# Sync-queue work order at the end of a diagonal block in a hand-synchronised pairwise bilinear kernel

A Trainium2 kernel in raw Bass, reviewed for correctness before it was run.

## The reference

~~~python
import numpy as np
import jax
import jax.numpy as jnp
def _softmax(x, axis=-1):
    return jax.nn.softmax(x, axis=axis)
def _gelu(x):
    return jax.nn.gelu(x, approximate=True)
def _silu(x):
    return jax.nn.silu(x)
def _sigmoid(x):
    return jax.nn.sigmoid(x)
def _layernorm(x, axis=-1, eps=1e-05):
    m = jnp.mean(x, axis=axis, keepdims=True)
    v = jnp.var(x, axis=axis, keepdims=True)
    return (x - m) / jnp.sqrt(v + eps)
def _scatter_add(tgt, idx, src, axis=0):
    return tgt.at[idx].add(src)
def _segment_sum(src, seg, n):
    return jax.ops.segment_sum(src, seg, n)
kernel_name = 'mk_rec_standalone_d1_rec_r8_e64205'
def setup_inputs(seed: int=0):
    np.random.seed(seed)
    _w = jnp.asarray
    def _rec_inputs():
        import jax
        import jax.numpy as jnp
        _rk = jax.random.key(seed)
        r_inputs = -0.000718957 + 1.00057 * jax.random.normal(jax.random.fold_in(_rk, 1), (2048, 40, 64), jnp.float32)
        return r_inputs
    r_inputs = _rec_inputs()
    def _L0_rec_setup():
        import jax, jax.numpy as jnp
        import numpy as np
        B, N, E = (1024, 40, 64)
        P = N * (N - 1) // 2
        def _pair_indices(n):
            row, col = ([], [])
            for i in range(n - 1):
                for j in range(i + 1, n):
                    row.append(i)
                    col.append(j)
            return (np.asarray(row), np.asarray(col))
        key = jax.random.key(seed)
        k1, k2 = jax.random.split(key)
        inputs = jax.random.normal(k1, (B, N, E), dtype=jnp.float32)
        std = float(np.sqrt(2.0 / (E + E)))
        param = jax.random.normal(k2, (E, P, E), dtype=jnp.float32) * std
        return {'inputs': inputs, 'param': param}
    _L0_rec_all = _L0_rec_setup()
    _L0_rec_in = {k: v for k, v in _L0_rec_all.items() if k in ('param',)}
    del _L0_rec_all
    return {'r_inputs': r_inputs, 'L0_rec_param': _L0_rec_in['param']}
def reference(r_inputs, L0_rec_param):
    import jax
    import jax.numpy as jnp
    def _L0_rec_ref(inputs, param):
        import jax, jax.numpy as jnp
        import numpy as np
        B, N, E = (1024, 40, 64)
        P = N * (N - 1) // 2
        def _pair_indices(n):
            row, col = ([], [])
            for i in range(n - 1):
                for j in range(i + 1, n):
                    row.append(i)
                    col.append(j)
            return (np.asarray(row), np.asarray(col))
        n = inputs.shape[1]
        rowidx, colidx = _pair_indices(n)
        p = inputs[:, rowidx]
        q = inputs[:, colidx]
        out = jnp.einsum('bie,fie,bif->bi', p, param, q)
        return out[:, None, :]
    y = _L0_rec_ref(r_inputs, L0_rec_param)
    return y
_drawn_inputs = setup_inputs
def setup_inputs(seed=0):
    import zlib
    import numpy as np
    out = dict(_drawn_inputs(seed))
    spreads = {}
    factors = {}
    for name, (base, spread) in spreads.items():
        noise = np.random.default_rng([zlib.crc32(name.encode()), seed]).standard_normal(out[name].shape)
        drawn = base * np.exp(spread * noise) if base else spread * noise
        out[name] = jnp.asarray(drawn.astype(out[name].dtype))
    for name, factor in factors.items():
        out[name] = (out[name] * factor).astype(out[name].dtype)
    return out
~~~

## The kernel before

This version deadlocked:

~~~text
DeadlockException: Deadlock detected!
simulate(): machine quiescent with 25 timeline(s) still parked — deadlock:
  core 0 I-2555: parked on DeviceAcquire { device: Engine { engine: PE, component: WAIT_STAGE }, role: OTHER, parts: DeviceParts { mask: 65535, mode: 0 } }
  core 0 I-2555: parked on SemWait { wait: SyncWait { sync_type: semaphore, id: 105, ant_name: Some("turn_out"), wait_mode: sem_ge_imm, wait_value: Some(71), wait_reg: None }, receive_overhead_ns: 29 }
  core 0 I-2556: parked on DeviceAcquire { device: Engine { engine: PE, component: WAIT_STAGE }, role: OTHER, parts: DeviceParts { mask: 65535, mode: 0 } }
  core 0 I-2557: parked on DeviceAcquire { device: Engine { engine: PE, component: WAIT_STAGE }, role: OTHER, parts: DeviceParts { mask: 65535, mode: 0 } }
  core 0 I-2558: parked on DeviceAcquire { device: Engine { engine: PE, component: WAIT_STAGE }, role: OTHER, parts: DeviceParts { mask: 65535, mode: 0 } }
  core 0 I-2561: parked on DeviceAcquire { device: Engine { engine: PE, component: WAIT_STAGE }, role: OTHER, parts: DeviceParts { mask: 65535, mode: 0 } }
  core 0 I-5936: parked on SemWait { wait: SyncWait { sync_type: semaphore, id: 128, ant_name: Some("t_ready"), wait_mode: sem_ge_imm, wait_value: Some(388), wait_reg: None }, receive_overhead_ns: 7 }
  core 0 I-5938: parked on DeviceAcquire { device: Engine { engine: DVE, component: WAIT_STAGE }, role: OTHER, parts: DeviceParts { mask: 65535, mode: 0 } }
[cut]
~~~

~~~python
from contextlib import ExitStack
import concourse.bass as bass
from concourse import mybir
from concourse.alu_op_type import AluOpType as ALU
F32 = mybir.dt.float32
F32R = mybir.dt.float32r
ACT = mybir.ActivationFunctionType
P = 128
BLK = 8
NJ = BLK // 2
BANK = 512
HALF = 1024
NC = HALF // BANK
LAST = [(2, 6), (3, 7)]
RECT = ([(j, d) for j in range(NJ) for d in range(2)]
        + [(j, d) for j in range(NJ) for d in range(2, BLK) if (j, d) not in LAST] + LAST)
DIAG = [(0, 1), (0, 2), (0, 3), (0, 4), (0, 5), (0, 6), (0, 7), (1, 4), (1, 3), (1, 6), (1, 5), (1, 7),
        (2, 5), (2, 7)] + LAST
def last_use(units, what, value):
    return max([s for s, u in enumerate(units) if u[what] == value], default=-1)
def build(nc, x, w, out):
    B, N, E = x.shape
    NPAIR = w.shape[1]
    assert E * 2 == P and N % BLK == 0 and B % HALF == 0 and NPAIR == N * (N - 1) // 2
    ROWS = N // BLK
    HALVES = B // HALF
    WJ = BLK * 2 * E
    ND = 3
    NG = -(-NPAIR // P)
    def pair(n, m):
        return n * (2 * N - n - 1) // 2 + m - n - 1
    UR, UD = len(RECT), len(DIAG)
    def row_of(half, mb):
        return half * ROWS + ROWS - 1 - mb
    def first_block(half, mb):
        return half * ROWS * (ROWS + 1) // 2 + sum(r + 1 for r in range(mb + 1, ROWS))
    def first_unit(half, mb):
        return sum(first_unit_rows(r) for _ in range(half) for r in range(ROWS)) + sum(
            first_unit_rows(r) for r in range(mb + 1, ROWS))
    def first_unit_rows(r):
        return r * UR + UD
    NK = first_block(HALVES, ROWS - 1)
    tasks, slot_tasks = [], {}
    def add_tasks(place, new):
        for i, t in new:
            slot_tasks.setdefault((place, i), []).append(len(tasks))
            tasks.append(t)
    def x_tasks(xb, half):
        return [("x", xb, half, c, j) for c in range(NC) for j in range(NJ)]
    low = {g: min(m // BLK for n in range(N) for m in range(n + 1, N) if pair(n, m) // P == g) for g in range(NG)}
    def done_groups(half, mb):
        return [(g, half) for g in sorted(low, reverse=True) if low[g] == mb]
    add_tasks("start", [(0, t) for t in x_tasks(ROWS - 1, 0) + x_tasks(ROWS - 2, 0)])
    for half in range(HALVES):
        new = [t for xb in (range(ROWS - 3, -1, -1) if half == 0 else [0]) for t in x_tasks(xb, half)]
        pace = min(1.0, len(new) / (UR - 3)) if half == 0 else 1.0
        add_tasks(("first", half), [(2 + int(i / pace), t) for i, t in enumerate(new)])
        done = done_groups(half - 1, 1) + done_groups(half - 1, 0) if half else []
        for at, (g, h) in zip((15, UR - 3), done):
            add_tasks(("first", half), [(at + c, ("out", g, h, c, 0)) for c in range(NC)])
        for mb in range(ROWS - 1, -1, -1):
            new = x_tasks(mb + 1, half + 1) if mb + 1 < ROWS and half + 1 < HALVES else []
            add_tasks(("diag", half, mb), [(i + 1, t) for i, t in enumerate(new)])
            if mb == ROWS - 1:
                groups = done[2:]
            elif mb > 0 or half == HALVES - 1:
                groups = done_groups(half, mb + 1)[:1]
            else:
                groups = []
            for at, (g, h) in zip((UD - 5,) if len(groups) < 2 else (2, UD - 3), groups):
                add_tasks(("diag", half, mb), [(at + c, ("out", g, h, c, 0)) for c in range(NC)])
    end_groups = done_groups(HALVES - 1, 1)[1:] + done_groups(HALVES - 1, 0)
    add_tasks("end", [(0, ("out", g, h, c, 0)) for g, h in end_groups for c in range(NC)])
    assert sorted(t[1:3] for t in tasks if t[0] == "out" and t[3]) == [(g, h) for g in range(NG) for h in range(HALVES)]
    task_no = {t: i for i, t in enumerate(tasks)}
    out_order = [(t[1], t[2]) for t in tasks if t[0] == "out" and t[3] == 0]
    x_order = [(t[1], t[2]) for t in tasks if t[0] == "x" and t[3:] == (0, 0)]
    def segments(g):
        runs = []
        for n in range(N):
            a, b = max(pair(n, n + 1), g * P), min(pair(n, n + 1) + N - 1 - n, (g + 1) * P)
            if a < b:
                runs.append((a - g * P, n, n + 1 + a - pair(n, n + 1), b - a))
        return runs
    def width(g):
        return min(P, NPAIR - g * P)
    with ExitStack() as ctx:
        def sb(name, shape, dt=F32):
            return ctx.enter_context(nc.sbuf_tensor(name, shape, dt))
        def sem(name):
            return ctx.enter_context(nc.semaphore(name))
        xT = sb("xT", [P, (N // 2) * HALF])
        stack = sb("stack", [P, BLK, HALF], F32R)
        w_raw = sb("w_raw", [P, 2, WJ])
        w_hi = sb("w_hi", [P, NJ, WJ], F32R)
        w_lo = sb("w_lo", [P, NJ, WJ], F32R)
        x_part = sb("x_part", [P, ND, HALF], F32R)
        x_nat = sb("x_nat", [P, NC, BANK // P, BLK * E])
        prod = sb("prod", [P, 4, HALF])
        o_blk = sb("o_blk", [P, BANK])
        o_pair = sb("o_pair", [P, HALF])
        o_nat = sb("o_nat", [P, HALF // P, P])
        ident = sb("ident", [P, P])
        pick = sb("pick", [P, 64])
        psT = ctx.enter_context(nc.psum_tensor("psT", [P, 3, NC * BANK], F32))
        psO = ctx.enter_context(nc.psum_tensor("psO", [P, BANK], F32))
        psX = ctx.enter_context(nc.psum_tensor("psX", [P, BANK], F32))
        N_START = len(slot_tasks["start", 0])
        def turn_bank(t):
            return psT[:, t % 6 // 2, t % 2 * BANK:(t % 2 + 1) * BANK] if t < N_START else psX[:, :]
        def turn_before(t):
            return t - 6 if t < N_START else t - 1 if t > N_START else -1
        scratch = nc.dram_tensor("scratch", [N, N, B], F32, kind="Internal").ap()
        const_zero = sem("const_zero")
        const_ready = sem("const_ready")
        x_nat_ready = [sem(f"x_nat_ready{c}") for c in range(NC)]
        turned = sem("turned")
        turn_out = sem("turn_out")
        x_hi_ready = sem("x_hi_ready")
        x_lo_ready = sem("x_lo_ready")
        stack_hi_ready = [sem(f"stack_hi_ready{dm}") for dm in range(BLK)]
        stack_lo_ready = [sem(f"stack_lo_ready{dm}") for dm in range(BLK)]
        w_raw_ready = [sem(f"w_raw_ready{i}") for i in range(2)]
        w_hi_ready = sem("w_hi_ready")
        w_ready = sem("w_ready")
        t_ready = sem("t_ready")
        prod_ready = sem("prod_ready")
        sums_ready = sem("sums_ready")
        sums_out = sem("sums_out")
        scratch_ready = sem("scratch_ready")
        o_pair_ready = [sem(f"o_pair_ready{i}") for i in range(3)]
        stored = sem("stored")
        def pair_slot(o):
            n = max(0, o - (len(out_order) - 3))
            return [o_pair[:, :], x_part[:, 0, :].bitcast(F32), x_part[:, 1, :].bitcast(F32)][n], o_pair_ready[n]
        def o_pair_loads(o):
            mine = range(o + 1) if o < len(out_order) - 2 else [o]
            return 16 * sum(len(segments(out_order[i][0])) for i in mine)
        NITEM = 2 * (BLK // 2)
        def part(row, item):
            return x_part[:, (NITEM * row + item) % ND, :]
        def wait_part_free(eng, row, item):
            r, i = divmod(NITEM * row + item - ND, NITEM)
            if r >= 0:
                for dm in (i // 2 * 2, i // 2 * 2 + 1):
                    eng.wait_ge((stack_lo_ready if i % 2 else stack_hi_ready)[dm], 16 * (r + 1))
                if i % 2 == 0:
                    eng.wait_ge(x_lo_ready, BLK // 2 * r + i // 2 + 1)
        def x_pair(half, mb, p):
            return xT[:, (NJ * mb + p) * HALF:(NJ * mb + p + 1) * HALF]
        block = ctx.enter_context(nc.Block())
        def rect_blocks(eng, half, mb):
            k, u, start = first_block(half, mb), first_unit(half, mb), 0
            if mb == ROWS - 1:
                yield k, u, mb - 1, True
                start = 1
            if mb - start == 1:
                yield k + start, u + start * UR, mb - 1 - start, False
            elif mb > start:
                with eng.Fori(start, mb) as i:
                    yield k + i, u + i * UR, i * -1 + (mb - 1), False
        rect_slots = [s % 3 for s in range(UR)]
        diag_slots = {True: [(s + 2) % 3 for s in range(UD)], False: [s % 3 for s in range(UD)]}
        def tail(slots):
            return {v: max(s for s in range(len(slots)) if slots[s] == v) - len(slots) for v in range(3)}
        either_tail = {v: max(tail(rect_slots)[v], tail(diag_slots[True])[v]) for v in range(3)}
        @block.tensor
        def _(pe):
            def turn(t):
                kind, a, half, c, j = tasks[t]
                if turn_before(t) >= 0:
                    pe.wait_ge(turn_out, turn_before(t) + 1)
                if kind == "x":
                    if j == 0:
                        pe.wait_ge(x_nat_ready[c], 16 * (x_order.index((a, half)) + 1))
                    for q in range(4):
                        mm = pe.transpose(turn_bank(t)[:, q * P:(q + 1) * P], x_nat[:, c, q, j * P:(j + 1) * P], ident[:, :])
                else:
                    o, n = out_order.index((a, half)), width(a)
                    if c == 0:
                        pe.wait_ge(pair_slot(o)[1], o_pair_loads(o))
                    for q in range(4):
                        b0 = c * BANK + q * P
                        mm = pe.transpose(turn_bank(t)[:, q * n:(q + 1) * n], pair_slot(o)[0][0:n, b0:b0 + P], ident[0:n, 0:n])
                mm.then_inc(turned, 1)
            def sum_group(units, first_pos, seen, last):
                for s in (first_pos, first_pos + 1):
                    j, dm = units[s]
                    for c in range(NC):
                        q = 2 * (dm % 2) + c
                        r = 8 * j + dm // 2
                        mm = pe.matmul(psO[32 * q:32 * q + 32, :], pick[:, 32 - r:64 - r],
                                       prod[:, s % 4, c * BANK:(c + 1) * BANK],
                                       start=q not in seen, stop=last and s == first_pos + 1 or last and dm % 2 == 0)
                        seen.add(q)
                if last:
                    mm.then_inc(sums_ready, 1)
            def one_block(units, k, u, slots, before, place, row, head):
                seen = set()
                for s, (j, dm) in enumerate(units):
                    if all(v[0] != j for v in units[:s]):
                        pe.wait_ge(w_ready, k * NJ + (j + 1))
                    if all(v[1] != dm for v in units[:s]):
                        pe.wait_ge(stack_hi_ready[dm], 16 * (row + 1))
                        pe.wait_ge(stack_lo_ready[dm], 16 * (row + 1))
                    last = max([v for v in range(s) if slots[v] == slots[s]], default=None)
                    if last is None and before is not None:
                        last = before[slots[s]]
                    if last is not None:
                        pe.wait_ge(prod_ready, u + (last + 1))
                    elif s < 3:
                        pe.wait_ge(turn_out, N_START)
                    for c in range(NC):
                        t = psT[:, slots[s], c * BANK:(c + 1) * BANK]
                        xs = stack[:, dm, c * BANK:(c + 1) * BANK]
                        pe.matmul(t, w_hi[:, j, dm * P:(dm + 1) * P], xs, start=True, stop=False)
                        mm = pe.matmul(t, w_lo[:, j, dm * P:(dm + 1) * P], xs, start=False, stop=True)
                    mm.then_inc(t_ready, 1)
                    if s % 2 == 1:
                        if s > 1:
                            pe.wait_ge(prod_ready, u + (s - 1))
                            if s == 3 and not head:
                                pe.wait_ge(sums_out, k)
                            sum_group(units, s - 3, seen, False)
                        elif not head:
                            pe.wait_ge(prod_ready, u)
                            sum_group(RECT, UR - 2, {0, 1, 2, 3}, True)
                    for t in slot_tasks.get((place, s), []):
                        turn(t)
            pe.wait_ge(const_ready, 4)
            for t in slot_tasks["start", 0]:
                turn(t)
            for half in range(HALVES):
                for mb in range(ROWS - 1, -1, -1):
                    row = row_of(half, mb)
                    for k, u, nb, peeled in rect_blocks(pe, half, mb):
                        head = peeled and half == 0
                        before = None if head else tail(diag_slots[False]) if peeled else either_tail
                        one_block(RECT, k, u, rect_slots, before, ("first", half) if peeled else None, row, head)
                    one_block(DIAG, first_block(half, mb) + mb, first_unit(half, mb) + mb * UR, diag_slots[mb > 0],
                              tail(rect_slots if mb > 0 else diag_slots[True]), ("diag", half, mb), row, False)
            pe.wait_ge(prod_ready, first_unit(HALVES, ROWS - 1))
            sum_group(RECT, UR - 2, {0, 1, 2, 3}, True)
            for t in slot_tasks["end", 0]:
                turn(t)
        @block.vector
        def _(dve):
            dve.memset(ident[:, :], 0.0).then_inc(const_zero, 1)
            dve.memset(pick[:, :], 0.0).then_inc(const_zero, 1)
            dve.wait_ge(const_zero, 2)
            dve.memset(pick[0:64, 32:33], 1.0).then_inc(const_ready, 1)
            dve.memset(pick[64:128, 36:37], 1.0).then_inc(const_ready, 1)
            def one_block(units, slots, u, nb):
                at = [(nb * NJ + j) * HALF for j in range(NJ)]
                if not isinstance(nb, int):
                    at = [dve.snap(a) for a in at]
                for s, (j, dm) in enumerate(units):
                    dve.wait_ge(t_ready, u + (s + 1))
                    dve.tensor_tensor(prod[:, s % 4, :], psT[:, slots[s], :],
                                      xT[:, bass.ds(at[j], HALF)], ALU.mult).then_inc(prod_ready, 1)
            for p in range(BLK // 2):
                dve.wait_ge(x_hi_ready, p + 1)
                wait_part_free(dve, 0, 2 * p + 1)
                dve.tensor_tensor(part(0, 2 * p + 1), x_pair(0, ROWS - 1, p), part(0, 2 * p).bitcast(F32),
                                  ALU.subtract).then_inc(x_lo_ready, 1)
            for half in range(HALVES):
                for mb in range(ROWS - 1, -1, -1):
                    for k, u, nb, peeled in rect_blocks(dve, half, mb):
                        xb = ROWS - 2 if peeled else 0
                        dve.wait_ge(turn_out, task_no["x", xb, half, NC - 1, NJ - 1] + 1)
                        one_block(RECT, rect_slots, u, nb)
                    one_block(DIAG, diag_slots[mb > 0], first_unit(half, mb) + mb * UR, mb)
        END = float("inf")
        HI_POS = [-0.5, -0.4, 8.0, 12.9]
        LO_POS = [-0.5, 3.5, 12.5, 16.0]
        HI_COPY = [0.6, 0.7, 2.6, 8.6, 8.9, 12.6, 14.6, 15.7]
        LO_COPY = [5.3, 5.3, 7.1, 8.8, 15.1, 15.1, 20.4, 20.4]
        def follow(units, place, diag, more):
            work = []
            if more:
                work += [(last_use(units, 0, j) + 0.6, "w", j) for j in range(NJ)]
                if diag:
                    work += [(HI_POS[p], "hi", p) for p in range(BLK // 2)]
                    work += [(LO_POS[p], "lo", p) for p in range(BLK // 2)]
            work += [(i + 0.8, "turn", t) for (p, i), ts in slot_tasks.items() if p == place and p for t in ts]
            work.append((1.7, "sums", 0))
            return sorted(work)
        def next_row(half, mb):
            return (half, mb - 1) if mb else (half + 1, ROWS - 1)
        @block.scalar
        def _(act):
            def split_w(k, u_free, j):
                act.wait_ge(w_raw_ready[j % 2], (k * 2 + (j // 2 + 1)) * 64)
                if u_free is not None:
                    act.wait_ge(t_ready, u_free)
                act.activation(w_hi[:, j, :].rearrange("p (m a e) -> p m a e", a=2, e=E),
                               w_raw[:, j % 2, :].rearrange("p (a m e) -> p m a e", a=2, e=E),
                               ACT.Copy).then_inc(w_hi_ready, 1)
            def split_x(half, mb, p):
                act.wait_ge(turn_out, task_no["x", mb, half, NC - 1, p] + 1)
                wait_part_free(act, row_of(half, mb), 2 * p)
                act.activation(part(row_of(half, mb), 2 * p), x_pair(half, mb, p), ACT.Copy).then_inc(x_hi_ready, 1)
            def take_turned(t):
                kind, a, half, c, j = tasks[t]
                if kind == "x":
                    if half > 0:
                        act.wait_ge(prod_ready, first_unit(half - 1, a) + first_unit_rows(a))
                    dst = xT[:, (a * NJ + j) * HALF + c * BANK:(a * NJ + j) * HALF + (c + 1) * BANK]
                    src = turn_bank(t)
                else:
                    o, n = out_order.index((a, half)), width(a)
                    if o > 0:
                        act.wait_ge(stored, 16 * o)
                    dst = o_nat[:, 4 * c:4 * c + 4, 0:n]
                    src = turn_bank(t)[:, 0:4 * n].rearrange("p (q n) -> p q n", n=n)
                act.wait_ge(turned, t + 1)
                act.activation(dst, src, ACT.Copy).then_inc(turn_out, 1)
            def take_sums(k):
                act.wait_ge(sums_ready, k + 1)
                act.wait_ge(scratch_ready, k * 64)
                act.activation(o_blk[:, :], psO[:, :], ACT.Copy).then_inc(sums_out, 1)
            def one_block(units, k, u, place, diag=None, head=False, more=True):
                for pos, what, i in follow(units, place, diag, more):
                    if what == "w":
                        split_w(k + 1, u + (last_use(units, 0, i) + 1), i)
                    elif what == "hi":
                        split_x(*next_row(*diag), i)
                    elif what == "turn":
                        take_turned(i)
                    elif what == "sums" and not head:
                        take_sums(k - 1)
            turns = slot_tasks["start", 0]
            for t in turns[:8]:
                take_turned(t)
            split_x(0, ROWS - 1, 0)
            split_w(0, None, 0)
            split_x(0, ROWS - 1, 1)
            split_w(0, None, 1)
            for t in turns[8:12]:
                take_turned(t)
            split_x(0, ROWS - 1, 2)
            split_w(0, None, 2)
            for t in turns[12:]:
                take_turned(t)
            split_w(0, None, 3)
            split_x(0, ROWS - 1, 3)
            for half in range(HALVES):
                for mb in range(ROWS - 1, -1, -1):
                    for k, u, nb, peeled in rect_blocks(act, half, mb):
                        one_block(RECT, k, u, ("first", half) if peeled else None, head=peeled and half == 0)
                    k = first_block(half, mb) + mb
                    one_block(DIAG, k, first_unit(half, mb) + mb * UR, ("diag", half, mb), (half, mb), more=k + 1 < NK)
            take_sums(NK - 1)
            for t in slot_tasks["end", 0]:
                take_turned(t)
        @block.gpsimd
        def _(pool):
            pool.wait_ge(const_zero, 2)
            pool.affine_select(out=ident[:, :], in_=ident[:, :], compare_op=ALU.not_equal, fill=1.0, base=0,
                               pattern=[[-1, P]], channel_multiplier=1).then_inc(const_ready, 2)
            def split_w(k, j):
                pool.wait_ge(w_hi_ready, k * NJ + (j + 1))
                pool.tensor_tensor(w_lo[:, j, :].rearrange("p (m a e) -> p m a e", a=2, e=E),
                                   w_raw[:, j % 2, :].rearrange("p (a m e) -> p m a e", a=2, e=E),
                                   w_hi[:, j, :].bitcast(F32).rearrange("p (m a e) -> p m a e", a=2, e=E),
                                   ALU.subtract).then_inc(w_ready, 1)
            def split_x(half, mb, p):
                row = row_of(half, mb)
                pool.wait_ge(x_hi_ready, BLK // 2 * row + p + 1)
                wait_part_free(pool, row, 2 * p + 1)
                pool.tensor_tensor(part(row, 2 * p + 1), x_pair(half, mb, p), part(row, 2 * p).bitcast(F32),
                                   ALU.subtract).then_inc(x_lo_ready, 1)
            for j in range(NJ):
                split_w(0, j)
            for half in range(HALVES):
                for mb in range(ROWS - 1, -1, -1):
                    for k, u, nb, peeled in rect_blocks(pool, half, mb):
                        for j in range(NJ):
                            split_w(k + 1, j)
                    k = first_block(half, mb) + mb
                    for pos, what, i in follow(DIAG, None, True, k + 1 < NK):
                        if what == "w":
                            split_w(k + 1, i)
                        elif what == "lo":
                            split_x(*next_row(half, mb), i)
        @block.sync
        def _(sp):
            blocks = [(half, mb, nb) for half in range(HALVES) for mb in range(ROWS - 1, -1, -1)
                      for nb in list(range(mb - 1, -1, -1)) + [mb]]
            def load_w(k, j):
                half, mb, nb = blocks[k]
                if 4 * k + j >= 2:
                    sp.wait_ge(w_ready, 4 * k + j - 1)
                d0 = 2 * j + 1 if nb == mb else 0
                for a in range(2):
                    i = pair(BLK * nb + 2 * j + a, BLK * mb + d0)
                    for r in range(2):
                        sp.dma_start(w_raw[64 * r:64 * r + 64, j % 2, (a * BLK + d0) * E:(a + 1) * BLK * E],
                                     w[:, i:i + BLK - d0, :].rearrange("f i e -> f (i e)")).then_inc(w_raw_ready[j % 2], 16)
            def load_x(xb, half, c):
                o = x_order.index((xb, half))
                if o > 0:
                    pxb, ph = x_order[o - 1]
                    sp.wait_ge(turned, task_no["x", pxb, ph, c, NJ - 1] + 1)
                b0 = half * HALF + c * BANK
                sp.dma_start(x_nat[:, c, :, :],
                             x[b0:b0 + BANK, BLK * xb:BLK * xb + BLK, :].rearrange("(t p) n e -> p t (n e)", p=P)
                             ).then_inc(x_nat_ready[c], 16)
            def copy_part(row, u_free, dm, lo):
                item = dm // 2 * 2 + lo
                sp.wait_ge(x_lo_ready if lo else x_hi_ready, BLK // 2 * row + dm // 2 + 1)
                if u_free is not None:
                    sp.wait_ge(t_ready, u_free)
                here = 64 * (dm % 2)
                to = 64 - here if lo else here
                sp.dma_start(stack[to:to + 64, dm, :].bitcast(F32), part(row, item)[here:here + 64, :].bitcast(F32)
                             ).then_inc((stack_lo_ready if lo else stack_hi_ready)[dm], 16)
            def write_sums(k):
                half, mb, nb = blocks[k]
                sp.wait_ge(sums_out, k + 1)
                for q in range(4):
                    a, c = q // 2, q % 2
                    b0 = half * HALF + c * BANK
                    dst = scratch[BLK * nb:BLK * nb + BLK, BLK * mb:BLK * mb + BLK, b0:b0 + BANK]
                    sp.dma_start(dst.rearrange("n (d a) b -> n d a b", a=2)[:, :, a, :],
                                 o_blk[32 * q:32 * q + 32, :]).then_inc(scratch_ready, 16)
            def load_pairs(o, k_last):
                g, half = out_order[o]
                sp.wait_ge(scratch_ready, 64 * (k_last + 1))
                if 1 <= o < len(out_order) - 2:
                    pg, ph = out_order[o - 1]
                    sp.wait_ge(turned, task_no["out", pg, ph, NC - 1, 0] + 1)
                for p0, n, m, cnt in segments(g):
                    sp.dma_start(pair_slot(o)[0][p0:p0 + cnt, :],
                                 scratch[n, m:m + cnt, half * HALF:(half + 1) * HALF]).then_inc(pair_slot(o)[1], 16)
            def store(o):
                g, half = out_order[o]
                sp.wait_ge(turn_out, task_no["out", g, half, NC - 1, 0] + 1)
                sp.dma_start(out[half * HALF:(half + 1) * HALF, 0, P * g:P * g + width(g)].rearrange("(t p) i -> p t i", p=P),
                             o_nat[:, :, 0:width(g)]).then_inc(stored, 16)
            load_x(ROWS - 1, 0, 0)
            load_x(ROWS - 1, 0, 1)
            load_w(0, 0)
            load_w(0, 1)
            load_x(ROWS - 2, 0, 0)
            for dm, lo in ((0, 0), (1, 0), (0, 1), (1, 1)):
                copy_part(0, None, dm, lo)
            load_x(ROWS - 2, 0, 1)
            load_w(0, 2)
            for dm, lo in ((2, 0), (3, 0), (2, 1), (3, 1)):
                copy_part(0, None, dm, lo)
            load_w(0, 3)
            for dm, lo in ((4, 0), (5, 0), (4, 1), (5, 1), (6, 0), (7, 0), (6, 1), (7, 1)):
                copy_part(0, None, dm, lo)
            spare = {k: [] for k in range(NK + 1)}
            for o, (g, h) in enumerate(out_order):
                p, i = next(at for at, ts in slot_tasks.items() if task_no["out", g, h, NC - 1, 0] in ts)
                if p == "end":
                    continue
                k = first_block(p[1], ROWS - 1) if p[0] == "first" else first_block(p[1], p[2]) + p[2]
                if p[0] == "diag" and p[2] > 0 and i > UD // 2 and (p[2] < ROWS - 1):
                    spare[k - 1].append((10.0, "pairs", o))
                elif p[0] == "diag" and p[2] > 0 and i < UD // 2:
                    spare[k - 1].append((10.0, "pairs", o))
                else:
                    spare[k].append((max(5.0, i - 11.1), "pairs", o))
                if k + 1 < NK and i > UR // 2:
                    spare[k + 1].append((7.0, "store", o))
                elif k + 1 < NK and p[0] == "diag" and i > UD // 2:
                    spare[k + 1].append((7.0, "store", o))
                else:
                    spare[k].append((i + 0.9, "store", o))
            for half in range(1, HALVES):
                for c in range(NC):
                    spare[first_block(half - 1, ROWS - 1) + 1].append((-1 + c, "x", (ROWS - 1, half, c)))
                    for mb in range(ROWS - 2, 1, -1):
                        spare[first_block(half - 1, mb - 1)].append((10 + 4 * c, "x", (mb, half, c)))
                    for mb in (1, 0):
                        spare[first_block(half - 1, mb) + mb].append((13 + 4.8 * c, "x", (mb, half, c)))
            for k, (half, mb, nb) in enumerate(blocks):
                diag, peeled = nb == mb, k == first_block(half, ROWS - 1)
                units = DIAG if diag else RECT
                place = ("diag", half, mb) if diag else ("first", half) if peeled else None
                row = row_of(half, mb)
                work = []
                if k + 1 < NK:
                    work += [(2.0, "w", 0), (4.2, "w", 1)]
                    work += [(last_use(units, 0, j) + 3.0, "w", j + 2) for j in range(2)]
                    if diag:
                        work += [(HI_COPY[dm], "copy", (row, dm, 0)) for dm in range(BLK)]
                        work += [(LO_COPY[dm], "copy", (row, dm, 1)) for dm in range(BLK)]
                if k > 0:
                    work.append((1.75, "sums", k - 1))
                work += spare[k]
                late = [(pos - len(units), what, i) for pos, what, i in work if pos >= len(units) + 1]
                if k + 1 < NK:
                    spare[k + 1] += late
                    work = [v for v in work if v[0] < len(units) + 1]
                if k == 0:
                    for xb in range(ROWS - 3, -1, -1):
                        for c in range(NC):
                            before = task_no["x", xb + 1, 0, c, NJ - 1]
                            at = next((i for (p, i), ts in slot_tasks.items() if p == place and before in ts), -1)
                            work.append((at + 0.9 if at >= 0 else -4, "x", (xb, 0, c)))
                for pos, what, i in sorted(work, key=lambda v: v[0]):
                    if what == "w":
                        load_w(k + 1, i)
                    elif what == "copy":
                        h, b = divmod(i[0], ROWS)
                        u = first_unit(h, ROWS - 1 - b) + (ROWS - 1 - b) * UR
                        copy_part(i[0] + 1, u + (last_use(DIAG, 1, i[1]) + 1), *i[1:])
                    elif what == "sums":
                        write_sums(i)
                    elif what == "pairs":
                        load_pairs(i, k - 1)
                    elif what == "store":
                        store(i)
                    else:
                        load_x(*i)
            load_pairs(out_order.index(end_groups[0]), NK - 2)
            write_sums(NK - 1)
            for g, h in end_groups[1:]:
                load_pairs(out_order.index((g, h)), NK - 1)
            for g, h in end_groups:
                store(out_order.index((g, h)))
            sp.wait_ge(stored, 16 * len(out_order))
def kernel(r_inputs, L0_rec_param):
    import numpy as np
    import concourse.bacc as bacc
    from concourse.bass_utils import run_bass_kernel_spmd
    nc = bacc.Bacc("TRN2", target_bir_lowering=False, num_devices=1)
    x = np.ascontiguousarray(r_inputs)
    w = np.ascontiguousarray(L0_rec_param)
    x_ap = nc.dram_tensor("x", x.shape, F32, kind="ExternalInput").ap()
    w_ap = nc.dram_tensor("w", w.shape, F32, kind="ExternalInput").ap()
    out_ap = nc.dram_tensor("out", (x.shape[0], 1, w.shape[1]), F32, kind="ExternalOutput").ap()
    build(nc, x_ap, w_ap, out_ap)
    r = run_bass_kernel_spmd(nc, [{"x": x, "w": w}], core_ids=[0])
    return r.results[0]["out"]
~~~

## The change

The kernel computes x_n · W_nm · x_m for all 780 pairs of 40 fields. It splits both operands into high and low float32r parts and walks 8×8 blocks row by row over two batch halves, with every semaphore placed by hand. The sync engine's DMAs are sorted by a position within each block, and work that falls past a block's end is normally pushed into the next block's list. The edit makes the diagonal block of row `mb == 1` keep its late work, so those copies and loads are issued before the diagonal block of row 0, which follows it directly.

~~~diff
--- before.py
+++ after.py
@@ -492,9 +492,9 @@
                 if k > 0:
                     work.append((1.75, "sums", k - 1))
                 work += spare[k]
                 late = [(pos - len(units), what, i) for pos, what, i in work if pos >= len(units) + 1]
-                if k + 1 < NK:
+                if k + 1 < NK and not (diag and mb == 1):
                     spare[k + 1] += late
                     work = [v for v in work if v[0] < len(units) + 1]
                 if k == 0:
                     for xb in range(ROWS - 3, -1, -1):
~~~

## The check

The check is the build for the chip, then a run in the instruction-level simulator with its race detector on. The run must end, and the outputs must be finite and agree with the reference within bounds. The ways it can end:

A. it passes
B. a data race: two accesses to the same memory (SBUF, PSUM or DRAM) that nothing orders, a PSUM bank conflict among them
C. a semaphore race: a wait that different increments can meet, or an increment or clear that is not ordered with a wait and can change what the wait sees
D. deadlock or hang: instructions wait on each other for ever, whether the build finds the cycle, the simulator stops, or the run times out
E. NaN or inf turns up in an output or on the way
F. wrong values: finite, but they differ from the reference by more than the check allows
G. a read of memory that was never written or still holds another tile's data, or an access out of bounds
H. the build refuses the kernel: no space, an operand or instruction that the hardware rules do not allow, or a check of the builder such as low-precision accumulation
I. the chip stops the program with an error

## The review, before the run

**The old stop.** Half 0 has blocks 0..14, and block 13 is the diagonal of `mb == 1`. PE waits for `turn_out` 71 and DVE for `t_ready` 388 = 384+4, so both stand in block 14.
- ACT starts block 14 with `hi` 0 and 1 (-0.5, -0.4). For item 1, `wait_part_free(act, 5, 2)` gives divmod(39, 8) = (4, 7), so ACT needs `stack_lo_ready[6]` and `[7]` >= 80.
- Those copies (`LO_COPY` 20.4) had been pushed to 4.4 in block 14, behind `write_sums(13)` at 1.75.
- `write_sums(13)` waits for `sums_out` 14, which ACT gives at 1.7, after `hi` 1. That closes the cycle.

**Block 13 now.** After 15.7, SP issues `load_x(1,1,1)` (17.8) and the low copies of dm 6 and 7 (20.4).
- The load needs `turned` >= 68, given by PE at slot 8 of block 13.
- The copies need `t_ready` >= 383 and 384, plus `x_lo_ready` >= 20.
- Pool's `lo` 3 comes after its `w2` and `w3`. Their raw loads go out at 9.0 and 14.0, earlier in SP's list.
- ACT's `hi` 3 needs low copies 2 and 3 (7.1, 8.8).
- Turns 68 and 69 need pair load 2 and store 1, both in block 12.
- Nothing here needs block 14, so SP gets through.

**Block 14.** ACT passes `hi` 0, `hi` 1, sums 13 and turn 70.
- Turn 74 needs `x_nat_ready[1]` >= 144, which the 17.8 load now supplies earlier.
- `hi` 2 needs low copies 0 and 1 at 5.3. `w0` needs only the 2.0 load and unit 6.
- Late items again move to block 15 (x at 1.8, low copies at 4.4). Block 15 is a rectangle whose ACT list has no `hi`, and sums 14 comes first. The same holds after blocks 4, 8, 11, 19, 23 and 26.

**Half 1, which the old run never reached.**
- Block 15: turn 82 (slot 6) needs the x load at 1.8. Pairs 3 (5.0) precede turns 86 and 87, store 3 is at 16.9, and pairs 4 (18.9) precede turns 88 and 89.
- Block 19: pairs 5 load in block 18, store 5 is at 3.9, and pairs 6 (5.0) need `turned` 92 from slot 3. Turn 92 needs `stored` 96, which store 5 gives.
- Block 28 takes the new branch too, and its two late copies close on the same waits.
- Block 29: pairs 10, store 9, then store 10. ACT's turn 100 needs `stored` 160, from store 9.
- End: stores 11 to 13 alternate with turns 102 to 107. The final wait is 16·14, and there are 14 stores.

**Buffers.**
- `prod` (4 slots): PE sums units s-3 and s-2 before the matmul whose `t_ready` lets DVE overwrite them. Safe.
- `psT`: `tail` and `either_tail` give the right previous user, or a later unit, at every block change. Safe.
- `psO`: PE waits for `sums_out` >= k at s == 3. Safe.
- `psX`: each turn waits for the previous copy. Safe.
- `stack`: a copy waits for the last use of its dm in `DIAG`. dm 0 has no diagonal use, but the row's later part waits cover its earlier copies. Safe.
- `x_part` reused as pair slots 12 and 13: `scratch_ready` 1920 implies that every row-9 copy has landed. Safe.
- `o_nat` by `stored`, `o_pair` by `turned`, `w_raw` by `w_ready`. Safe.
- The Trainium skill's "DMA: Bandwidth & Descriptors" says DMAs on one queue finish in no fixed order. No wait here relies on such order: cumulative counts are met in full before the next use.
- `scratch`: each `k_last` covers its group (o=9: 26, o=10: 28, o=12: 29). Diagonal junk is finite and never read.

**Numerics.** The edit moves only the issue order. The high/low products and the fp32 sums stay as they were.

**Least trust:** the hand-placed positions in blocks 14 to 19 of SP, ACT and PE, which have not run in this order before.

A 0.84, B 0.04, C 0.02, D 0.06, E 0.005, F 0.02, G 0.01, H 0.003, I 0.002

Forecast: A.

## The result

The version passed the check.

## Why

**What differs between the two runs.** The version before stopped in a deadlock. This one passed. The only change is the guard `if k + 1 < NK and not (diag and mb == 1):`, so the place of the late items in SP's list decides the outcome.

**The old cycle, in code order.** Half 0 has blocks 0 to 14. Block 13 is the diagonal of `mb == 1`, and block 14 is the diagonal of `mb == 0`.
- SP's old list for block 14 had `write_sums(13)` at 1.75. The low copies of dm 6 and 7 came later, at 20.4 - 16 = 4.4.
- ACT's list for block 14 has `hi` 1 at -0.4, then the sums at 1.7, then turn 70 at 1.8.
- SP, at `sp.wait_ge(sums_out, k + 1)`, waited for ACT's sums.
- ACT, at `hi` 1, waited for the copies. Item 2 of row 5 gives divmod(39, 8) = (4, 7), so it needs `stack_lo_ready[6]` and `[7]` at 80.

The printed lines agree with this. A wait on `turn_out` 71 is PE's turn 71 waiting for ACT's copy of turn 70. A wait on `t_ready` 388 is 384 + 4, the fourth unit of block 14.

**Why the new order ends.** Both low copies now go out in block 13, before `write_sums(13)`. Their suppliers all lie in block 13 or earlier.
- `t_ready` 383 and 384 come from PE's units 14 and 15 of `DIAG`. The high copy of dm 7, at 15.7, already waited for 384 in the old order.
- `x_lo_ready` 20 comes from Pool's `lo` 3, which follows `w2` and `w3`. SP issues their raw loads at 9.0 and 14.0.
- Pool's `lo` 3 also needs the high copies of dm 4 and 5 (8.9 and 12.6) and `x_lo_ready` 19.
- The kept `load_x(1, 1, 1)` at 17.8 needs `turned` 68. PE gives it with turn 67, at slot 8 of block 13.

**Why the other spills are harmless.** Blocks 4, 8, 11, 14, 19, 23 and 26 still push late copies on. Each is followed by a rectangle, where ACT's `follow` has no `hi` entries, so sums come out without the copies. Block 28 also takes the new branch and closes on the same kind of waits. Block 29 has `more` false, so ACT has no `hi` there either.

**Why the moved accesses stay ordered.** The change moves calls and keeps their waits. `sp.wait_ge(t_ready, u_free)` still holds each moved `stack` write until PE's last diagonal use of that dm. `load_x` still waits for the turns that read `x_nat[:, 1]`. The arithmetic is untouched.

**Small slips that would break it (not run).**
- A guard on `mb == 0` would leave block 13's copies behind `write_sums(13)`, and the old cycle would return.
- Dropping the `u_free` wait from `copy_part` would let high copies, such as that of dm 7 at 15.7, overwrite `stack` rows that PE still reads. For the two moved low copies, `x_lo_ready` 20 already follows ACT's `w` 3, which waits for `t_ready` 384.

**What the evidence does not settle.** The earlier trace is cut, and the ACT and SP entries are not printed, so that half of the cycle is counted from the code. The runs do not show which of the kept items was enough: keeping only the two copies in block 13 is not run. No timing is shown, so the cost of holding SP until the end of block 13 is unknown.

## On a chip

The pass covers one set of simulated timings and leaves open the speed and the float32r accuracy on silicon; nothing shown decides those. The order itself rests on the code's semaphore waits; for the DMAs these are waits for full counts, which the skill page on DMA gives as the only sign that all data has landed.

## The review in hindsight

The forecast was right. The deciding step was to rebuild the old cycle with numbers, among them "`stack_lo_ready[6]` and `[7]` >= 80", and then to follow every item now kept in block 13 back to its supplier: "Nothing here needs block 14, so SP gets through." It also asked where the same spill still happens and noted that the following block "is a rectangle whose ACT list has no `hi`".

Going on into half 1 mattered, since the earlier run stopped before it.

One supplier was left out: Pool's `lo` 3 also waits for the high copies of dm 4 and 5. They stand earlier in SP's list, so the conclusion did not depend on it. The note on dm 0 names only the part waits; the old reads of dm 0 are covered by `t_ready`, since `last_use` gives -1 and `u_free` becomes `u`, the count of all units before the block.

## What to carry to other kernels

Where a queue's work list spills past the end of a block, check what the next block puts in front of the spilled items. If another engine needs a spilled item before it releases the one in front, the two queues deadlock. Test this at each place where the sequence of block kinds changes: here the same spill was harmless before a rectangle and fatal before block 14, a second diagonal whose ACT list still has `hi` entries. When a call is moved earlier, trace each of its waits to its supplier, and check that the supplier needs nothing that the same queue issues after the new place.
